# A change to a kernel

A Trainium2 kernel in raw Bass. Each change is traced through the code before it is run; then its result is given, and at the end why.

## The kernel

This version passes the check below. Parts that the changes do not touch are left out, as marked.

~~~python
from contextlib import ExitStack
import concourse.bass as bass
from concourse import mybir
ALU = mybir.AluOpType
ACT = mybir.ActivationFunctionType
AX = mybir.AxisListType
F32 = mybir.dt.float32
F16 = mybir.dt.float16
I32 = mybir.dt.int32
U32 = mybir.dt.uint32
P = 128
SLOTS = 32
UNIT_SLOTS = 24
W_TOP = 2.0 ** 9
V_TOP = 2.0 ** 10
A_TOP = 2.0 ** 10
TINY = 1e-30
EXPONENT = 0x7F800000
def units_of_slot(s):
    if s < UNIT_SLOTS:
# ... lines 21 to 26 stand in the diff
    BATCH, SEQ = x.shape
    DH = gamma.shape[0]
    H = D // DH
    INTER = w_up.shape[0]
    DC = D // P
    FT = INTER // P
    T = 512
    NB = BATCH * SEQ // T
    QUADS = H // 4
    GROUPS = 2 * INTER // 512
    GU_UNITS = GROUPS * DC
    UNITS = GU_UNITS + FT
    PARAMS = 9 * 16
    assert VOCAB == P and SEQ == 256 and D == 512 and DH == 32 and FT == 16 and T == 2 * SEQ
    x_rows = x.rearrange("(n s) t -> n (s t)", s=2)
    x_cols = x.rearrange("(n s) (c p) -> n p (s c)", s=2, p=P)
    out_rows = out.rearrange("(n s) (c p) d -> n (s c) p d", s=2, p=P)
# ... lines 44 to 46 left out
    with ctx:
# ... lines 48 to 54 left out
        att = sb("att", [P, 2, H, P], F16)
# ... lines 56 to 63 left out
        xT = sb("xT", [P, 2, DC, T], F16)
        h1 = sb("h1", [P, 2, 4, D])
        oT = sb("oT", [P, 2, QUADS, T], F16)
        prod = sb("prod", [P, 2, T])
        p16 = sb("p16", [P, 2, 4, T], F16)
        cnt = sb("cnt", [P, T])
        onehotT = sb("onehotT", [P, T], F16)
        onehot = sb("onehot", [P, 4, P], F16)
        ids_b = sb("ids_b", [P, T], I32)
        ids_c = sb("ids_c", [P, 4], I32)
        ids_f = sb("ids_f", [P, 4])
        wide = sb("wide", [P, D])
# ... lines 76 to 83 stand in the diff
        mv = sb("mv", [P, 2])
# ... lines 85 to 87 left out
        su_u = sb("su_u", [P, DC])
        su_d = sb("su_d", [P, FT])
        ws_g = sb("ws_g", [P, 2 * FT])
        ws_d = sb("ws_d", [P, DC])
        sc = sb("sc", [P, 2 * FT])
        kap = sb("kap", [P, FT])
        vn = sb("vn", [P, 16])
        gl = sb("gl", [P, 8])
        k_o, k_d = gl[:, 0:1], gl[:, 1:2]
        raw = [hid[:, 0, 0:8, :].rearrange("p a b -> p (a b)").bitcast(F32),
# ... lines 98 to 107 stand in the diff
        g32 = wgu[:, :, :, :, :].rearrange("p a b c d -> p (a b c d)").bitcast(F32)
        d32 = wd[:, :, :, :].rearrange("p a b c -> p (a b c)").bitcast(F32)
# ... lines 110 to 114 left out
        xTf = d32[:, 4608:5120]
        qk = d32[:, 5120:6144]
# ... lines 117 to 122 stand in the diff
        GATE, UP = banks[0:2], banks[2:4]
        Y = banks[0:4]
        PICK = banks[4:6]
        COUNT = banks[7]
        HEADS = [banks[6 + i][:, 0:8 * (DH + 1)].rearrange("p (i d) -> p i d", d=DH + 1) for i in range(2)]
        WOUT = banks[6:8]
        TURN, HADA = banks[0:2], banks[2:4]
# ... lines 130 to 132 left out
        emb_ss emb_n t_ready t_copied vt_ready vt_copied proj_ready tok_ready x1_ready qkv_ready
        feat_ready score_ready a_sq a_hi a_lo v_hi v_lo wo_hi wo_lo wo_scale
        wv_sq wv_ss wv_diag wo_sq pow_asked pow_given qk_turned qk_copied
        gu_ss gu_rn gu_pow gu_diag mixA_dve mixA_pool mixB_dve mixB_pool
        turned turned_copied hada_ready w_hi w_lo
        d_land0 d_land1 d_land2 d_land3 d_ss d_mix_dve d_mix_pool d_diag e_ready e_reduced
        onehotT_ready onehot_ready count_ready count_copied picked p_done ph_done pl_done
        heads_ready den_done rden_done o_done oh_done ol_done o_flipped oT_done
        wo_ready h1_done bn_done mv_done ve_done rstd_done xn_done xh_done xl_done
        flip_ready xT_done
        gate_ready up_ready silu_done a_done ah_done al_done y_ready y_done y_last_done""".split()
        S = {n: sem(n) for n in names}
# ... lines 145 to 147 left out
        def _(sp):
# ... lines 149 to 155 left out
            def gu_load(g):
                if g >= 3:
                    sp.wait_ge(S["turned"], 4 * (g - 2))
# ... lines 159 to 173 stand in the diff
                    sp.wait_ge(S["onehotT_ready"], n)
                    nc.sync.dma_start(ids_b[:, :], x_rows[bass.ds(n, 1), :].broadcast_to([P, T])).then_inc(S["ids_land"], 16)
                    sp.wait_ge(S["c_land"], 16)
# ... lines 177 to 179 left out
                for m in range(4):
                    sp.wait_ge(S["c_land"], 16)
                    if m < 3:
# ... lines 183 to 189 stand in the diff
            block_io(NB - 1, None)
            sp.wait_ge(S["stored"], 16 * 4 * NB)
            sp.wait_ge(S["h_stored"], 16)
        @block.gpsimd
        def _(pool):
            steps = [0]
            def link(ins):
                steps[0] += 1
                ins.then_inc(S["pool_step"], 1)
                pool.wait_ge(S["pool_step"], steps[0])
            link(nc.gpsimd.memset(mhalf[:, :], -0.5))
            def power(dst, src):
                return nc.gpsimd.tensor_tensor(dst, src, mhalf[:, 0:src.shape[1]], ALU.pow)
            def part(v):
                return v[:, :, 0:v.shape[2] * 5 // 8]
            def gu_mix(g, st):
                src, dst = (raw[g % 3], mixed) if st == 0 else (mixed, raw[g % 3])
                v, t = [x.rearrange("p (q a b) -> p q a b", a=2, b=P << st) for x in (src, dst)]
                if st == 0:
                    pool.wait_ge(S["gu_land%d" % (g % 3)], 16 * (g // 3 + 1))
                    if g:
                        pool.wait_ge(S["mixB_dve"], g)
                        pool.wait_ge(S["mixB_pool"], g)
                else:
                    pool.wait_ge(S["gu_rn"], g + 1)
                    pool.wait_ge(S["mixA_dve"], g + 1)
                    pool.wait_ge(S["mixA_pool"], g + 1)
                nc.gpsimd.tensor_tensor(part(t[:, :, 1, :]), part(v[:, :, 0, :]), part(v[:, :, 1, :]), ALU.subtract)\
                    .then_inc(S["mixA_pool" if st == 0 else "mixB_pool"], 1)
                if st == 1:
                    power(rn[:, 4 * g:4 * g + 4], ss[:, 4 * g:4 * g + 4]).then_inc(S["gu_pow"], 1)
# ... lines 221 to 233 left out
            power(red[:, 3:4], red[:, 2:3]).then_inc(S["wo_scale"], 1)
            gu_mix(0, 0)
# ... lines 236 to 293 stand in the diff
                    nc.gpsimd.tensor_tensor(x16[:, 1, :], wide[:, :], x16[:, 0, :], ALU.subtract)\
                        .then_inc(S["xl_done"], 1)
            def feed(b, s):
                if s < FT:
                    pool.wait_ge(S["ah_done"], FT * b + s + 1)
# ... lines 299 to 306 stand in the diff
                    attend(b + 1, s)
# ... lines 308 to 310 left out
        def _(dve):
            steps = [0]
            def link(ins):
                steps[0] += 1
                ins.then_inc(S["dve_step"], 1)
                dve.wait_ge(S["dve_step"], steps[0])
            def power_of_two(dst, src):
                return nc.vector.tensor_scalar(dst.bitcast(U32), src.bitcast(U32), EXPONENT, None, ALU.bitwise_and)
            def butterfly(t, v, done):
                k = v.shape[3] * 5 // 8
                nc.vector.tensor_tensor(t[:, :, 0, :], v[:, :, 0, :], v[:, :, 1, :], ALU.add)
                nc.vector.tensor_tensor(t[:, :, 1, k:], v[:, :, 0, k:], v[:, :, 1, k:], ALU.subtract).then_inc(done, 1)
            def gu_mix(g, st):
                src, dst = (raw[g % 3], mixed) if st == 0 else (mixed, raw[g % 3])
                v, t = [x.rearrange("p (q a b) -> p q a b", a=2, b=P << st) for x in (src, dst)]
                if st == 0:
                    dve.wait_ge(S["gu_land%d" % (g % 3)], 16 * (g // 3 + 1))
                    if g:
# ... lines 329 to 338 stand in the diff
            def gu_scale(g):
                c = slice(4 * g, 4 * g + 4)
# ... lines 341 to 352 stand in the diff
            dve.wait_ge(S["pow_given"], 1)
            nc.vector.scalar_tensor_tensor(embn, emb_s, stat[:, 1:2], nw_b, ALU.mult, ALU.mult).then_inc(S["emb_n"], 1)
            dve.wait_ge(S["wv_sq"], 4)
            nc.vector.tensor_scalar(vn[:, 0:4], vn[:, 12:16], TINY, None, ALU.max).then_inc(S["wv_ss"], 1)
            dve.wait_ge(S["wv_diag"], 1)
            link(power_of_two(vn[:, 4:8], vn[:, 4:8]))
# ... lines 359 to 365 stand in the diff
            dve.wait_ge(S["pow_given"], 2)
            nc.vector.tensor_scalar(h_tok, banks[7][:, :], stat[:, 3:4], None, ALU.mult).then_inc(S["tok_ready"], 1)
# ... lines 368 to 383 left out
            nc.vector.tensor_scalar(k_o, gl[:, 4:5], 2.0 ** -15 / V_TOP, None, ALU.mult).then_inc(S["wo_scale"], 1)
            nc.vector.memset(val[:, 0, :, DH:DH + 1], 1.0)
            nc.vector.memset(val[:, 1, :, DH:DH + 1], 0.0).then_inc(S["v_lo"], 1)
            gu_mix(0, 0)
            gu_mix(0, 1)
            dve.wait_ge(S["par_land"], PARAMS)
            dve.wait_ge(S["qkv_ready"], 1)
            def heads(v, n=2 * H):
                return v.rearrange("p (h d) -> p h d", d=DH)
            def wide_row(v, n):
                return v.rearrange("p (a d) -> p a d", a=1).broadcast_to([P, n, DH])
            for i in range(2):
                last = nc.vector.tensor_tensor(heads(qk[:, 512 * i:512 * i + 512]), heads(banks[2 + i][:, :]),
# ... lines 397 to 409 left out
            nc.vector.scalar_tensor_tensor(val[:, 1, :, 0:DH], heads(banks[4][:, :]), V_TOP, val[:, 0, :, 0:DH],
                                           ALU.mult, ALU.subtract)\
                .then_inc(S["v_lo"], 1)
# ... lines 413 to 418 stand in the diff
                                               ALU.mult, ALU.subtract).then_inc(S["wo_lo"], 1)
            att_v = att[:, :, :, :].rearrange("p l (q j) v -> p l j q v", j=4)
            for j in range(4):
                dve.wait_ge(S["a_hi"], j + 1)
                nc.vector.scalar_tensor_tensor(att_v[:, 1, j, :, :], sq[:, j, :].rearrange("p (q v) -> p q v", v=P), 32.0,
                                               att_v[:, 0, j, :, :], ALU.mult, ALU.subtract).then_inc(S["a_lo"], 1)
            link(nc.vector.tensor_scalar(su_u[:, :], su_u[:, :], W_TOP, None, ALU.mult))
            def down_bound():
                link(nc.vector.scalar_tensor_tensor(sc[:, :], inv, 1.0 / (W_TOP * D ** 0.5), ws_g[:, :], ALU.mult, ALU.mult))
                link(nc.vector.tensor_tensor(ebound, ws_g[:, 0:FT], ws_g[:, FT:2 * FT], ALU.mult))
                link(nc.vector.tensor_scalar(ebound.bitcast(U32), ebound.bitcast(U32), 0x7FFFFFFF, None, ALU.bitwise_and))
                link(nc.vector.scalar_tensor_tensor(ebound, inv[:, 0:FT], float(D), ebound, ALU.mult, ALU.mult))
                link(nc.vector.tensor_tensor(ebound, inv[:, FT:2 * FT], ebound, ALU.mult))
                link(nc.vector.tensor_scalar(ebound, ebound, TINY, None, ALU.max))
                link(nc.vector.reciprocal(ebound, ebound))
# ... lines 434 to 486 stand in the diff
                    nc.vector.scalar_tensor_tensor(wgu[:, 1, u // 4, u % 4, :], HADA[u % 2][:, :], su_u[:, u % 4:u % 4 + 1],
                                                   wgu[:, 0, u // 4, u % 4, :], ALU.mult, ALU.subtract).then_inc(S["w_lo"], 1)
                else:
                    f = u - GU_UNITS
                    nc.vector.scalar_tensor_tensor(wd[:, 1, f, :], HADA[u % 2][:, :], su_e[:, f:f + 1],
                                                   wd[:, 0, f, :], ALU.mult, ALU.subtract).then_inc(S["w_lo"], 1)
# ... lines 493 to 505 left out
            def attend(n, s):
# ... lines 507 to 515 left out
                if s in (4, 8, 12, 16):
# ... lines 517 to 529 left out
                    for k in range(2):
                        last = nc.vector.tensor_tensor(
                            wide[:, 256 * k:256 * k + 256].rearrange("p (i d) -> p i d", d=DH), HEADS[k][:, :, 0:DH],
# ... lines 533 to 540 stand in the diff
                    row = h1[:, bass.ds(n % 2, 1), m, :].rearrange("p a d -> p (a d)")
# ... lines 542 to 556 left out
            def feed(b, s):
                if s < FT:
# ... lines 559 to 563 left out
                    nc.vector.scalar_tensor_tensor(a32[:, :], UP[s % 2][:, :], kap[:, s:s + 1], sg[:, :],
                                                   ALU.mult, ALU.mult).then_inc(S["a_done"], 1)
            def finish(b, m):
                i = 4 * b + m
# ... lines 568 to 581 stand in the diff
# ... lines 582 to 584 left out
                    if s in (20, 24, 28):
# ... lines 586 to 592 stand in the diff
                finish(NB - 1, m)
        @block.scalar
        def _(act):
# ... lines 596 to 604 left out
            def square_sum(dst, src, name):
                if squares:
# ... lines 607 to 613 stand in the diff
                act.wait_ge(S["gu_land%d" % (g % 3)], 16 * (g // 3 + 1))
                for i in range(4):
                    square_sum(ss[:, 4 * g + i:4 * g + i + 1], raw[g % 3][:, 512 * i:512 * i + 512], "gu_ss")
# ... lines 617 to 623 stand in the diff
# ... lines 624 to 640 left out
            nc.scalar.dma_start(h_table, h_tok).then_inc(S["h_stored"], 16)
            for u in range(10, 16):
                small_copy(u)
# ... lines 644 to 649 stand in the diff
            for k in range(DC):
                act.wait_ge(S["t_ready"], 17 + k)
                copy(wo_t[:, 0, k, :], TURN[k % 2][:, :], scale=vn[:, k:k + 1]).then_inc(S["wo_hi"], 1)
# ... lines 653 to 662 left out
            def turn_copy(u):
                act.wait_ge(S["turned"], u + 1)
                if u >= 2:
# ... lines 666 to 672 stand in the diff
                    act.wait_ge(S["a_lo"], 4)
                    act.wait_ge(S["h_stored"], 16)
                if u < GU_UNITS:
                    copy(wgu[:, 0, u // 4, u % 4, :], HADA[u % 2][:, :], scale=su_u[:, u % 4:u % 4 + 1]).then_inc(S["w_hi"], 1)
                else:
                    f = u - GU_UNITS
                    if f == 0:
                        act.wait_ge(S["e_ready"], 3)
                    copy(wd[:, 0, f, :], HADA[u % 2][:, :], scale=su_e[:, f:f + 1]).then_inc(S["w_hi"], 1)
            def attend(n, s):
# ... lines 683 to 686 left out
                if s < H:
                    i = H * n + s
                    act.wait_ge(S["p_done"], i + 1)
# ... lines 690 to 715 stand in the diff
            def feed(b, s):
                if s < FT:
                    i = FT * b + s
                    act.wait_ge(S["gate_ready"], i + 1)
                    nc.scalar.activation(sg[:, :], GATE[s % 2][:, :], ACT.Silu, scale=sc[:, s:s + 1]).then_inc(S["silu_done"], 1)
                    act.wait_ge(S["a_done"], i + 1)
# ... lines 722 to 739 stand in the diff
                    attend(b + 1, s)
# ... lines 741 to 744 left out
        def _(pe):
            mm = nc.tensor.matmul
            def turn(bank, pieces, rights, done):
                for i in range(4):
                    if rights is None:
                        last = nc.tensor.transpose(bank[:, i * P:(i + 1) * P], pieces(i), ident)
                    else:
                        last = mm(bank[:, i * P:(i + 1) * P], pieces(i), rights(i), start=True, stop=True)
                last.then_inc(done, 1)
# ... lines 754 to 760 left out
            def small_unit(u):
                if u >= 2 and u < 18:
                    pe.wait_ge(S["t_copied"], u - 1)
                if u >= 18:
# ... lines 765 to 771 stand in the diff
# ... lines 772 to 804 left out
            def turn_unit(u):
                if u >= 2:
                    pe.wait_ge(S["turned_copied"], u - 1)
                else:
                    pe.wait_ge(S["wo_lo"], 3 + u)
                if u < GU_UNITS:
                    g, k = u // 4, u % 4
                    if k == 0:
                        pe.wait_ge(S["gu_diag"], g + 1)
# ... lines 814 to 830 stand in the diff
                    pe.wait_ge(S["w_lo"], u - 1)
                else:
                    pe.wait_ge(S["a_sq"], 4)
                mm(HADA[u % 2][:, :], hada, wt[:, u % 2, :], start=True, stop=True).then_inc(S["hada_ready"], 1)
            def attend(n, s):
                if s == 0:
# ... lines 837 to 841 left out
                    for i in range(2):
                        c = SEQ * i
# ... lines 844 to 862 stand in the diff
                        pe.wait_ge(S["count_copied"], n + 1)
                    for m in range(4):
                        for j in range(4):
                            for w, p in ((0, 0), (1, 0), (0, 1)):
                                first = m % 2 == 0 and j == 0 and w == 0 and p == 0
                                final = m % 2 == 1 and j == 3 and p == 1
# ... lines 869 to 876 stand in the diff
                        for m in range(4):
# ... lines 878 to 885 stand in the diff
                    bank = PICK[m % 2][:, :].bitcast(F16)
                    for i in range(2):
                        for k in range(DC):
# ... lines 889 to 896 stand in the diff
# ... lines 897 to 903 left out
            def feed(b, s):
# ... lines 905 to 920 left out
                else:
# ... lines 922 to 929 left out
                    for f in range(4 * part, 4 * part + 4):
                        last = split_mm(Y[m][:, :], [hid[:, l, f, c] for l in range(2)],
                                        [wd[:, l, f, :] for l in range(2)], f == 0, f == FT - 1)
                    if part == 3:
# ... lines 934 to 943 stand in the diff
# ... lines 944 to 956 left out
    ident = np.eye(P, dtype=np.float32)
# ... lines 958 to 980 left out
~~~

## The check

Each version is built for the chip and then run in the instruction-level simulator with its race detector on. The run must end, and the outputs must be finite and agree with the reference within bounds. A version can fail by a data race, a semaphore race, a deadlock, NaN or inf, wrong values, a read of memory that it has not written, or a refusal by the build. The simulator fills memory that was never written with NaN and refuses most reads of bytes that still belong to an earlier tile. The race detector takes semaphore waits and drains, with what follows from them, as order. Queue order serves between TensorE's matmuls and transposes, except in the row-tile case below; on another engine it does not order a compute instruction's write after an earlier compute instruction's read, whatever the distance. It also counts as data races, when nothing orders them, two engines on one PSUM bank and 32-partition quadrant, reads included; two matmuls from different row tiles of one tiling mode into one bank and quadrant; and two Pool instructions in which different Q7 cores both read or both write the same 16 partitions, the cores being counted from each operand's start partition. A wait on an engine's compute instruction covers its earlier compute instructions. Most reads of SBUF or PSUM bytes last written under another tensor's name are refused, padding included.

## Change 1, to the kernel above

~~~diff
--- before.py
+++ after.py
@@ -21,6 +21,14 @@
         g = s // 3
         return [[4 * g, 4 * g + 1], [4 * g + 2], [4 * g + 3]][s % 3]
     return [32 + 2 * (s - UNIT_SLOTS), 33 + 2 * (s - UNIT_SLOTS)]
+SUMS_AT = (4, 8, 12, 16)
+O_FLIP_AT = (5, 9, 13, 18)
+ROWS_AT = (18, 20, 22, 24)
+WO_AT = (19, 21, 23, 25)
+X_FLIP_AT = (22, 24, 26, 28)
+DOWN_MIX_AT = ((3, 0, 0), (4, 0, 1), (5, 0, 2), (6, 0, 3), (7, 1, 0), (8, 1, 1), (9, 1, 2), (10, 2, 0), (11, 2, 1),
+               (12, 3, 0), (13, 3, 1), (18, 1, 3), (19, 3, 2), (20, 3, 3), (21, 2, 2), (22, 2, 3))
+DOWN_SQUARES_AT = (3, 6, 9, 12)
 def tower(nc, x, emb, norm_w, proj_w, wq, wk, wv, wo, gamma, beta, su_ug, su_dp, wsc_ug, wsc_dp,
           w_up, w_gate, w_down, c_square, c_half, c_column, out):
     VOCAB, D = emb.shape
@@ -76,8 +84,8 @@
         sg = sb("sg", [P, T])
         x16 = sg[:, :].bitcast(F16).rearrange("p (l d) -> p l d", l=2)
         a32 = sb("a32", [P, T])
-        o_out = a32
         h_row = sb("h_row", [P, D])
+        o_out = [a32, a32, a32, h_row]
         o16 = h_row[:, :].bitcast(F16).rearrange("p (l d) -> p l d", l=2)
         zr = sb("zr", [P, 4, 4])
         bn = sb("bn", [P, 6])
@@ -98,10 +106,11 @@
                hid[:, 0, 8:16, :].rearrange("p a b -> p (a b)").bitcast(F32),
                hid[:, 1, 0:8, :].rearrange("p a b -> p (a b)").bitcast(F32)]
         mixed = hid[:, 1, 8:16, :].rearrange("p a b -> p (a b)").bitcast(F32)
-        down_tmp = p16[:, :, :, :].rearrange("p a b c -> p (a b c)").bitcast(F32)
         late = h1[:, 1, :, :].rearrange("p a b -> p (a b)")
         wt = late[:, 0:1024].rearrange("p (a b) -> p a b", a=2)
-        diag = late[:, 1024:1536].rearrange("p (a b) -> p a b", a=4)
+        v_diag, gu_diag, d_diag = [x.rearrange("p (a b) -> p a b", a=4) for x in
+                                   (late[:, 1024:1536], a32[:, :], prod[:, 0, :])]
+        gu_diags = [gu_diag, v_diag]
         ss, rn, rnp, inv = [late[:, 1792 + 32 * i:1824 + 32 * i] for i in range(4)]
         ebound, einv, su_e, ssd, st4, red = [late[:, 1920 + 16 * i:1936 + 16 * i] for i in range(6)]
         ident, hada = late[:, 1536:1664], late[:, 1664:1792]
@@ -117,6 +126,12 @@
         qk2 = d32[:, 6144:7168]
         gb = d32[:, 7168:7232]
         stat = d32[:, 7232:7360]
+        quarter = [d32[:, 2048 * i:2048 * i + 2048] for i in range(4)]
+        spare = xT[:, :, :, :].rearrange("p a b c -> p (a b c)").bitcast(F32)
+        down_path = [[quarter[0], quarter[1], quarter[0], quarter[1], quarter[3]],
+                     [quarter[2], quarter[1], quarter[2], quarter[1], raw[2]],
+                     [quarter[0], spare, quarter[0], quarter[1], raw[0]],
+                     [quarter[2], spare, quarter[2], quarter[1], mixed]]
         qkT = d32[:, 2048:3072]
         sq = small_raw[0]
         banks = [ctx.enter_context(nc.psum_tensor(f"bank{i}", [P, 512], F32)) for i in range(8)]
@@ -159,15 +174,29 @@
                 src = (w_gate if g < GROUPS // 2 else w_up)[512 * (g % (GROUPS // 2)):512 * (g % (GROUPS // 2)) + 512, :]
                 nc.sync.dma_start(raw[g % 3].rearrange("p (a b) -> p a b", a=4),
                                   src.rearrange("(c p) d -> p c d", p=P)).then_inc(S[f"gu_land{g % 3}"], 16)
-            for g in range(GROUPS):
+            def down_load(dt):
+                if dt == 0:
+                    sp.wait_ge(S["score_ready"], 1)
+                    sp.wait_ge(S["feat_ready"], 1)
+                    sp.wait_ge(S["v_lo"], 2)
+                    sp.wait_ge(S["h_stored"], 16)
+                if dt >= 2:
+                    for who in ("d_mix_dve", "d_mix_pool"):
+                        sp.wait_ge(S[who], 3 if dt == 2 else 7)
+                nc.sync.dma_start(down_path[dt][0], w_down[dt * P:(dt + 1) * P, :]).then_inc(S[f"d_land{dt}"], 16)
+            for g in range(3):
                 gu_load(g)
-                if g == 2:
-                    nc.sync.dma_start(ids_b[:, :], x_rows[0:1, :].broadcast_to([P, T])).then_inc(S["ids_land"], 16)
-                    nc.sync.dma_start(ids_c[:, :], x_cols[0, :, :]).then_inc(S["idc_land"], 16)
-            for dt, group in enumerate((5, 6, 7, 7)):
-                sp.wait_ge(S["turned"], 4 * (group + 1))
-                dst = [raw[2], raw[0], raw[1], mixed][dt]
-                nc.sync.dma_start(dst, w_down[dt * P:(dt + 1) * P, :]).then_inc(S[f"d_land{dt}"], 16)
+            nc.sync.dma_start(ids_b[:, :], x_rows[0:1, :].broadcast_to([P, T])).then_inc(S["ids_land"], 16)
+            nc.sync.dma_start(ids_c[:, :], x_cols[0, :, :]).then_inc(S["idc_land"], 16)
+            down_load(0)
+            down_load(1)
+            gu_load(3)
+            gu_load(4)
+            down_load(2)
+            gu_load(5)
+            down_load(3)
+            gu_load(6)
+            gu_load(7)
             def block_io(b, n):
                 if n is not None:
                     sp.wait_ge(S["c_land"], 16)
@@ -183,7 +212,7 @@
                         sp.wait_ge(S["y_done"], 3 * b + m + 1)
                     else:
                         sp.wait_ge(S["y_last_done"], b + 1)
-                    nc.sync.dma_start(out_rows[bass.ds(b, 1), m, :, :].rearrange("a p d -> (a p) d"), o_out[:, :])\
+                    nc.sync.dma_start(out_rows[bass.ds(b, 1), m, :, :].rearrange("a p d -> (a p) d"), o_out[m][:, :])\
                         .then_inc(S["stored"], 16)
             with sp.Fori(0, NB - 1) as b:
                 block_io(b, b + 1)
@@ -236,58 +265,63 @@
             gu_mix(0, 1)
             pool.wait_ge(S["pow_asked"], 4)
             power(stat[:, 96:128], stat[:, 64:96]).then_inc(S["pow_given"], 1)
-            def down_mix(dt):
-                pool.wait_ge(S[f"d_land{dt}"], 16)
-                pool.wait_ge(S["d_ss"], 4 * dt + 4)
-                pool.wait_ge(S["heads_ready"], QUADS)
-                pool.wait_ge(S["pl_done"], H)
-                bufs = [[raw[2], raw[0], raw[1], mixed][dt], down_tmp]
-                for st in range(4):
-                    k = 4 * dt + st
-                    if k:
-                        pool.wait_ge(S["d_mix_dve"], k)
-                        pool.wait_ge(S["d_mix_pool"], k)
-                    a, c = [bufs[(st + i) % 2].rearrange("p (q a b) -> p q a b", a=2, b=P << st) for i in (0, 1)]
-                    nc.gpsimd.tensor_tensor(part(c[:, :, 1, :]), part(a[:, :, 0, :]), part(a[:, :, 1, :]), ALU.subtract)\
-                        .then_inc(S["d_mix_pool"], 1)
-            def down_scale():
-                pool.wait_ge(S["e_ready"], 1)
-                link(nc.gpsimd.partition_all_reduce(red[:, 4:5], st4[:, 8:9], P, bass.bass_isa.ReduceOp.add))
-                nc.gpsimd.partition_all_reduce(red[:, 5:6], st4[:, 9:10], P, bass.bass_isa.ReduceOp.max)\
-                    .then_inc(S["e_reduced"], 1)
-                pool.wait_ge(S["e_ready"], 2)
-                power(red[:, 7:8], red[:, 6:7]).then_inc(S["e_reduced"], 1)
+            gu_mix(1, 0)
+            def down_mix(k):
+                _, dt, st = DOWN_MIX_AT[k]
+                if st == 0:
+                    pool.wait_ge(S[f"d_land{dt}"], 16)
+                if st == 1:
+                    pool.wait_ge(S["d_ss"], 4 * dt + 4)
+                if k:
+                    pool.wait_ge(S["d_mix_dve"], k)
+                    pool.wait_ge(S["d_mix_pool"], k)
+                if k >= 11:
+                    pool.wait_ge(S["turned"], 4 * (7 if (dt, st) == (2, 3) else 6))
+                if (dt, st) == (3, 3):
+                    pool.wait_ge(S["mixB_dve"], GROUPS)
+                    pool.wait_ge(S["mixB_pool"], GROUPS)
+                a, c = [x.rearrange("p (q a b) -> p q a b", a=2, b=P << st) for x in down_path[dt][st:st + 2]]
+                nc.gpsimd.tensor_tensor(part(c[:, :, 1, :]), part(a[:, :, 0, :]), part(a[:, :, 1, :]), ALU.subtract)\
+                    .then_inc(S["d_mix_pool"], 1)
+            def down_scale(step):
+                if step == 0:
+                    pool.wait_ge(S["e_ready"], 1)
+                    link(nc.gpsimd.partition_all_reduce(red[:, 4:5], st4[:, 8:9], P, bass.bass_isa.ReduceOp.add))
+                    nc.gpsimd.partition_all_reduce(red[:, 5:6], st4[:, 9:10], P, bass.bass_isa.ReduceOp.max)\
+                        .then_inc(S["e_reduced"], 1)
+                else:
+                    pool.wait_ge(S["e_ready"], 2)
+                    power(red[:, 7:8], red[:, 6:7]).then_inc(S["e_reduced"], 1)
             def prepare(s):
-                g = s // 3 + 1
-                if g < GROUPS and s % 3 < 2:
-                    gu_mix(g, s % 3)
-                if s in (21, 23):
-                    down_mix((s - 21) // 2)
-                if s == UNIT_SLOTS:
-                    down_mix(2)
-                    down_mix(3)
-                    down_scale()
+                g, step = (s + 1) // 3 + 1, (s + 1) % 3
+                if g < GROUPS and step < 2:
+                    gu_mix(g, step)
+                for k in range(len(DOWN_MIX_AT)):
+                    if DOWN_MIX_AT[k][0] == s:
+                        down_mix(k)
+                if s in (21, 22):
+                    down_scale(s - 21)
             def attend(n, s):
                 if s < H:
                     h = s
                     pool.wait_ge(S["ph_done"], H * n + h + 1)
                     nc.gpsimd.tensor_tensor(p16[:, 1, h % 4, :], prod[:, h % 2, :], p16[:, 0, h % 4, :], ALU.subtract)\
                         .then_inc(S["pl_done"], 1)
-                if s in (4, 8, 12, 16):
-                    q = s // 4 - 1
+                if s in SUMS_AT:
+                    q = SUMS_AT.index(s)
                     pool.wait_ge(S["oh_done"], QUADS * n + q + 1)
                     nc.gpsimd.tensor_tensor(o16[:, 1, :], wide[:, :], o16[:, 0, :], ALU.subtract)\
                         .then_inc(S["ol_done"], 1)
-                if s in (17, 19, 21, 23):
-                    m = (s - 17) // 2
+                if s in ROWS_AT:
+                    m = ROWS_AT.index(s)
                     pool.wait_ge(S["h_stored"], 16)
                     pool.wait_ge(S["o_flipped"], QUADS * n + QUADS)
                     pool.wait_ge(S["h1_done"], 4 * n + m)
                     nc.gpsimd.indirect_dma_start(h_row[:, :], None, h_table,
                                                  bass.IndirectOffsetOnAxis(ids_c[:, m:m + 1].bitcast(U32), axis=0))\
                         .then_inc(S["hrow_land"], 16)
-                if s in (18, 20, 22, 24):
-                    m = (s - 18) // 2
+                if s in WO_AT:
+                    m = WO_AT.index(s)
                     pool.wait_ge(S["ve_done"], 4 * n + m + 1)
                     power(rstd[:, :], ve[:, :]).then_inc(S["rstd_done"], 1)
                     pool.wait_ge(S["xh_done"], 4 * n + m + 1)
@@ -299,8 +333,8 @@
                     nc.gpsimd.tensor_tensor(hid[:, 1, s, :], a32[:, :], hid[:, 0, s, :], ALU.subtract)\
                         .then_inc(S["al_done"], 1)
             for s in range(SLOTS):
+                attend(0, s)
                 prepare(s)
-                attend(0, s)
             with pool.Fori(0, NB - 1) as b:
                 for s in range(SLOTS):
                     feed(b, s)
@@ -329,10 +363,10 @@
                         dve.wait_ge(S["mixB_dve"], g)
                         dve.wait_ge(S["mixB_pool"], g)
                     butterfly(t, v, S["mixA_dve"])
+                else:
                     c = slice(4 * g, 4 * g + 4)
                     dve.wait_ge(S["gu_ss"], 4 * g + 4)
                     nc.vector.tensor_scalar(ss[:, c], ss[:, c], TINY, None, ALU.max).then_inc(S["gu_rn"], 1)
-                else:
                     dve.wait_ge(S["mixA_dve"], g + 1)
                     dve.wait_ge(S["mixA_pool"], g + 1)
                     butterfly(t, v, S["mixB_dve"])
@@ -341,12 +375,12 @@
                 dve.wait_ge(S["gu_pow"], g + 1)
                 link(power_of_two(rnp[:, c], rn[:, c]))
                 nc.vector.reciprocal(inv[:, c], rnp[:, c])
-                if g:
-                    dve.wait_ge(S["turned"], 4 * g)
-                else:
+                if g > 1:
+                    dve.wait_ge(S["turned"], 4 * (g - 1))
+                elif g == 1:
                     dve.wait_ge(S["t_ready"], 16)
                 for i in range(4):
-                    last = nc.vector.tensor_scalar(diag[:, i, :], ident, rnp[:, 4 * g + i:4 * g + i + 1], None, ALU.mult)
+                    last = nc.vector.tensor_scalar(gu_diags[g % 2][:, i, :], ident, rnp[:, 4 * g + i:4 * g + i + 1], None, ALU.mult)
                 last.then_inc(S["gu_diag"], 1)
             dve.wait_ge(S["emb_ss"], 1)
             nc.vector.tensor_scalar(stat[:, 0:1], stat[:, 10:11], 1.0 / D, 1e-6, ALU.mult, ALU.add).then_inc(S["pow_asked"], 1)
@@ -359,7 +393,7 @@
             link(nc.vector.reciprocal(vn[:, 8:12], vn[:, 4:8]))
             dve.wait_ge(S["c_land"], 16)
             for rt in range(DC):
-                last = nc.vector.tensor_scalar(diag[:, rt, :], ident, vn[:, 4 + rt:5 + rt], None, ALU.mult)
+                last = nc.vector.tensor_scalar(v_diag[:, rt, :], ident, vn[:, 4 + rt:5 + rt], None, ALU.mult)
             last.then_inc(S["wv_diag"], 1)
             dve.wait_ge(S["emb_ss"], 2)
             nc.vector.tensor_scalar(stat[:, 2:3], stat[:, 11:12], 1.0 / D, 1e-6, ALU.mult, ALU.add).then_inc(S["pow_asked"], 1)
@@ -413,6 +447,7 @@
             dve.wait_ge(S["pow_given"], 4)
             nc.vector.tensor_tensor(heads(qk2), heads(qk), per_head(stat[:, 96:128]), ALU.mult).then_inc(S["feat_ready"], 1)
             gu_scale(0)
+            gu_mix(1, 0)
             for k in range(DC):
                 dve.wait_ge(S["wo_hi"], k + 1)
                 nc.vector.scalar_tensor_tensor(wo_t[:, 1, k, :], TURN[k % 2][:, :], vn[:, k:k + 1], wo_t[:, 0, k, :],
@@ -434,53 +469,60 @@
                 link(power_of_two(ebound, ebound))
                 link(nc.vector.reciprocal(einv, ebound))
                 link(nc.vector.scalar_tensor_tensor(kap[:, :], ebound, 2.0 ** 15, sc[:, FT:2 * FT], ALU.mult, ALU.mult))
-            def down_mix(dt):
-                dve.wait_ge(S[f"d_land{dt}"], 16)
-                dve.wait_ge(S["d_ss"], 4 * dt + 4)
-                dve.wait_ge(S["heads_ready"], QUADS)
-                dve.wait_ge(S["pl_done"], H)
-                bufs = [[raw[2], raw[0], raw[1], mixed][dt], down_tmp]
-                for st in range(4):
-                    k = 4 * dt + st
-                    if k:
-                        dve.wait_ge(S["d_mix_dve"], k)
-                        dve.wait_ge(S["d_mix_pool"], k)
-                    a, c = [bufs[(st + i) % 2].rearrange("p (q a b) -> p q a b", a=2, b=P << st) for i in (0, 1)]
-                    butterfly(c, a, S["d_mix_dve"])
-            def down_scale():
-                link(nc.vector.reduce_sum(st4[:, 12:16], ssd.rearrange("p (a b) -> p a b", b=4), AX.X))
-                for _ in range(2):
-                    link(nc.vector.tensor_tensor(st4[:, 12:16], st4[:, 12:16], ws_d[:, :], ALU.mult))
-                nc.vector.reduce_sum(st4[:, 8:9], st4[:, 12:16], AX.X)
-                nc.vector.reduce_max(st4[:, 9:10], einv, AX.X).then_inc(S["e_ready"], 1)
-                dve.wait_ge(S["turned"], GU_UNITS)
-                for i in range(4):
-                    last = nc.vector.tensor_scalar(diag[:, i, :], ident, ws_d[:, i:i + 1], None, ALU.mult)
-                last.then_inc(S["d_diag"], 1)
-                dve.wait_ge(S["e_reduced"], 1)
-                link(nc.vector.tensor_tensor(red[:, 6:7], red[:, 5:6], red[:, 5:6], ALU.mult))
-                nc.vector.scalar_tensor_tensor(red[:, 6:7], red[:, 4:5], TINY, red[:, 6:7], ALU.max, ALU.mult)\
-                    .then_inc(S["e_ready"], 1)
-                dve.wait_ge(S["e_reduced"], 2)
-                link(power_of_two(gl[:, 3:4], red[:, 7:8]))
-                link(nc.vector.tensor_scalar(einv, einv, gl[:, 3:4], 2.0 ** 9, ALU.mult, ALU.mult))
-                link(nc.vector.tensor_tensor(su_e, einv, su_d[:, :], ALU.mult))
-                link(nc.vector.reciprocal(gl[:, 5:6], gl[:, 3:4]))
-                nc.vector.tensor_scalar(k_d, gl[:, 5:6], 2.0 ** -24 / INTER ** 0.5, None, ALU.mult).then_inc(S["e_ready"], 1)
+            def down_mix(k):
+                _, dt, st = DOWN_MIX_AT[k]
+                if st == 0:
+                    dve.wait_ge(S[f"d_land{dt}"], 16)
+                if st == 1:
+                    dve.wait_ge(S["d_ss"], 4 * dt + 4)
+                if k:
+                    dve.wait_ge(S["d_mix_dve"], k)
+                    dve.wait_ge(S["d_mix_pool"], k)
+                if k >= 11:
+                    dve.wait_ge(S["turned"], 4 * (7 if (dt, st) == (2, 3) else 6))
+                if (dt, st) == (3, 3):
+                    dve.wait_ge(S["mixB_dve"], GROUPS)
+                    dve.wait_ge(S["mixB_pool"], GROUPS)
+                a, c = [x.rearrange("p (q a b) -> p q a b", a=2, b=P << st) for x in down_path[dt][st:st + 2]]
+                butterfly(c, a, S["d_mix_dve"])
+            def down_scale(step):
+                if step == 0:
+                    dve.wait_ge(S["d_ss"], 4 * DC)
+                    link(nc.vector.reduce_sum(st4[:, 12:16], ssd.rearrange("p (a b) -> p a b", b=4), AX.X))
+                    for _ in range(2):
+                        link(nc.vector.tensor_tensor(st4[:, 12:16], st4[:, 12:16], ws_d[:, :], ALU.mult))
+                    nc.vector.reduce_sum(st4[:, 8:9], st4[:, 12:16], AX.X)
+                    nc.vector.reduce_max(st4[:, 9:10], einv, AX.X).then_inc(S["e_ready"], 1)
+                    dve.wait_ge(S["pl_done"], H)
+                    for i in range(4):
+                        last = nc.vector.tensor_scalar(d_diag[:, i, :], ident, ws_d[:, i:i + 1], None, ALU.mult)
+                    last.then_inc(S["d_diag"], 1)
+                elif step == 1:
+                    dve.wait_ge(S["e_reduced"], 1)
+                    link(nc.vector.tensor_tensor(red[:, 6:7], red[:, 5:6], red[:, 5:6], ALU.mult))
+                    nc.vector.scalar_tensor_tensor(red[:, 6:7], red[:, 4:5], TINY, red[:, 6:7], ALU.max, ALU.mult)\
+                        .then_inc(S["e_ready"], 1)
+                else:
+                    dve.wait_ge(S["e_reduced"], 2)
+                    link(power_of_two(gl[:, 3:4], red[:, 7:8]))
+                    link(nc.vector.tensor_scalar(einv, einv, gl[:, 3:4], 2.0 ** 9, ALU.mult, ALU.mult))
+                    link(nc.vector.tensor_tensor(su_e, einv, su_d[:, :], ALU.mult))
+                    link(nc.vector.reciprocal(gl[:, 5:6], gl[:, 3:4]))
+                    nc.vector.tensor_scalar(k_d, gl[:, 5:6], 2.0 ** -24 / INTER ** 0.5, None, ALU.mult).then_inc(S["e_ready"], 1)
             def prepare(s):
-                g = s // 3 + 1
+                g, step = (s + 1) // 3 + 1, (s + 1) % 3
                 if g < GROUPS:
-                    if s % 3 < 2:
-                        gu_mix(g, s % 3)
+                    if step < 2:
+                        gu_mix(g, step)
                     else:
                         gu_scale(g)
-                if s in (21, 23):
-                    down_mix((s - 21) // 2)
-                if s == UNIT_SLOTS:
+                for k in range(len(DOWN_MIX_AT)):
+                    if DOWN_MIX_AT[k][0] == s:
+                        down_mix(k)
+                if s == 20:
                     down_bound()
-                    down_mix(2)
-                    down_mix(3)
-                    down_scale()
+                if s in (21, 22, 23):
+                    down_scale(s - 21)
             def unit(u):
                 dve.wait_ge(S["w_hi"], u + 1)
                 if u < GU_UNITS:
@@ -533,8 +575,8 @@
                             zr[:, 2 * k:2 * k + 2, :].rearrange("p m (h a) -> p (m h) a", a=1).broadcast_to([P, 8, DH]),
                             ALU.mult)
                     last.then_inc(S["o_done"], 1)
-                if s in (18, 20, 22, 24):
-                    m = (s - 18) // 2
+                if s in WO_AT:
+                    m = WO_AT.index(s)
                     i = 4 * n + m
                     dve.wait_ge(S["wo_ready"], i + 1)
                     dve.wait_ge(S["hrow_land"], 16 * (i + 1))
@@ -568,14 +610,16 @@
                 dve.wait_ge(S["y_ready"], i + 1)
                 if m:
                     dve.wait_ge(S["stored"], 16 * i)
-                nc.vector.scalar_tensor_tensor(o_out[:, :], Y[m][:, :], k_d,
+                nc.vector.scalar_tensor_tensor(o_out[m][:, :], Y[m][:, :], k_d,
                                                h1[:, bass.ds(b % 2, 1), m, :].rearrange("p a d -> p (a d)"),
                                                ALU.mult, ALU.add).then_inc(S["y_done" if m < 3 else "y_last_done"], 1)
             ids(0)
             for s in range(SLOTS):
+                attend(0, s)
+                us = units_of_slot(s)
+                unit(us[0])
                 prepare(s)
-                attend(0, s)
-                for u in units_of_slot(s):
+                for u in us[1:]:
                     unit(u)
             with dve.Fori(0, NB - 1) as b:
                 for s in range(SLOTS):
@@ -586,7 +630,6 @@
                         finish(b, (s - 20) // 4)
                     attend(b + 1, s)
                 finish(b, 3)
-                dve.wait_ge(S["stored"], 64 * b + 64)
             for s in range(SLOTS):
                 feed(NB - 1, s)
             for m in range(4):
@@ -607,7 +650,7 @@
                     act.wait_ge(S[squares["last"]], squares[squares["last"]])
                 squares[name] = squares.get(name, 0) + 1
                 squares["last"] = name
-                nc.scalar.activation(a32[:, :], src, ACT.Square, accum_out=dst).then_inc(S[name], 1)
+                nc.scalar.activation(sg[:, :], src, ACT.Square, accum_out=dst).then_inc(S[name], 1)
             def copy(dst, src, **kw):
                 return nc.scalar.activation(dst, src, ACT.Copy, **kw)
             def gu_squares(g):
@@ -617,7 +660,7 @@
             def down_squares(dt):
                 act.wait_ge(S[f"d_land{dt}"], 16)
                 for i in range(4):
-                    src = [raw[2], raw[0], raw[1], mixed][dt]
+                    src = down_path[dt][0]
                     square_sum(ssd[:, 4 * dt + i:4 * dt + i + 1], src[:, 512 * i:512 * i + 512], "d_ss")
             act.wait_ge(S["e_land"], 32)
             square_sum(stat[:, 10:11], emb_s, "emb_ss")
@@ -644,6 +687,7 @@
             act.wait_ge(S["vt_ready"], 2)
             copy(xTf, banks[6][:, :]).then_inc(S["vt_copied"], 1)
             gu_squares(0)
+            gu_squares(1)
             act.wait_ge(S["qkv_ready"], 1)
             copy(val[:, 0, :, 0:DH], banks[4][:, :].rearrange("p (h d) -> p h d", d=DH), scale=V_TOP).then_inc(S["v_hi"], 1)
             act.wait_ge(S["wo_scale"], 5)
@@ -666,7 +710,7 @@
                     act.wait_ge(S["hada_ready"], u - 1)
                 copy(wt[:, u % 2, :], TURN[u % 2][:, :]).then_inc(S["turned_copied"], 1)
             def unit(u):
-                if u + 1 < UNITS and u + 1 != GU_UNITS:
+                if u + 1 < UNITS:
                     turn_copy(u + 1)
                 act.wait_ge(S["hada_ready"], u + 1)
                 if u == 0:
@@ -690,26 +734,28 @@
                     if s % 4 == 0:
                         act.wait_ge(S["heads_ready"], QUADS * n + s // 4)
                     copy(p16[:, 0, s % 4, :], prod[:, s % 2, :]).then_inc(S["ph_done"], 1)
-                if s in (4, 8, 12, 16):
-                    q = s // 4 - 1
+                if s in SUMS_AT:
+                    q = SUMS_AT.index(s)
                     act.wait_ge(S["o_done"], QUADS * n + q + 1)
+                    if q == 0 and not isinstance(n, int):
+                        act.wait_ge(S["stored"], 64 * n)
                     copy(o16[:, 0, :], wide[:, :]).then_inc(S["oh_done"], 1)
-                if s in (5, 9, 13, 17):
-                    q = (s - 5) // 4
+                if s in O_FLIP_AT:
+                    q = O_FLIP_AT.index(s)
                     act.wait_ge(S["o_flipped"], QUADS * n + q + 1)
                     if q == 0:
                         act.wait_ge(S["wo_ready"], 4 * n)
                     copy(oT[:, :, q, :], banks[6][:, :].bitcast(F16).rearrange("p (l t) -> p l t", l=2))\
                         .then_inc(S["oT_done"], 1)
-                if s in (20, 22, 24, 26):
-                    m = (s - 20) // 2
+                if s in X_FLIP_AT:
+                    m = X_FLIP_AT.index(s)
                     act.wait_ge(S["flip_ready"], 4 * n + m + 1)
-                    if s == 20:
+                    if m == 0:
                         act.wait_ge(S["up_ready"], FT * n)
                     copy(xT[:, :, :, m * P:(m + 1) * P],
                          PICK[m % 2][:, :].bitcast(F16).rearrange("p (l k t) -> p l k t", l=2, t=P)).then_inc(S["xT_done"], 1)
-                if s in (18, 20, 22, 24):
-                    m = (s - 18) // 2
+                if s in WO_AT:
+                    m = WO_AT.index(s)
                     act.wait_ge(S["xn_done"], 4 * n + m + 1)
                     act.wait_ge(S["flip_ready"], 4 * n + m)
                     copy(x16[:, 0, :], wide[:, :]).then_inc(S["xh_done"], 1)
@@ -722,18 +768,18 @@
                     copy(hid[:, 0, s, :], a32[:, :]).then_inc(S["ah_done"], 1)
             turn_copy(0)
             for s in range(SLOTS):
-                if s < UNIT_SLOTS and s % 3 == 0 and s // 3 + 1 < GROUPS:
-                    gu_squares(s // 3 + 1)
-                if s in (21, 23):
-                    down_squares((s - 21) // 2)
-                if s == UNIT_SLOTS:
-                    down_squares(2)
-                    down_squares(3)
+                us = units_of_slot(s)
+                unit(us[0])
+                if s == WO_AT[0]:
+                    act.wait_ge(S["d_ss"], 4 * DC)
+                    act.wait_ge(S["gu_ss"], 4 * GROUPS)
                 attend(0, s)
-                if s == UNIT_SLOTS:
-                    turn_copy(GU_UNITS)
-                for u in units_of_slot(s):
+                for u in us[1:]:
                     unit(u)
+                if s % 3 == 2 and (s + 1) // 3 + 1 < GROUPS:
+                    gu_squares((s + 1) // 3 + 1)
+                if s in DOWN_SQUARES_AT:
+                    down_squares(DOWN_SQUARES_AT.index(s))
             with act.Fori(0, NB - 1) as b:
                 for s in range(SLOTS):
                     feed(b, s)
@@ -765,7 +811,7 @@
                     pe.wait_ge(S["wo_lo"], u - 17)
                 w = small_raw[u // 4]
                 k = u % 4
-                r = (lambda i: diag[:, i, :]) if u // 4 == 3 else None
+                r = (lambda i: v_diag[:, i, :]) if u // 4 == 3 else None
                 turn(TURN[u % 2], lambda i: w[:, i, k * P:(k + 1) * P], r, S["t_ready"])
             pe.wait_ge(S["p_land"], 16)
             for u in range(4):
@@ -814,17 +860,17 @@
                         pe.wait_ge(S["mixB_dve"], g + 1)
                         pe.wait_ge(S["mixB_pool"], g + 1)
                     turn(TURN[u % 2], lambda i: raw[g % 3][:, 512 * i + k * P:512 * i + (k + 1) * P],
-                         lambda i: diag[:, i, :], S["turned"])
+                         lambda i: gu_diags[g % 2][:, i, :], S["turned"])
                 else:
                     f = u - GU_UNITS
                     if f == 0:
                         pe.wait_ge(S["d_diag"], 1)
                         pe.wait_ge(S["d_mix_dve"], 16)
                         pe.wait_ge(S["d_mix_pool"], 16)
-                    turn(TURN[u % 2], lambda i: [raw[2], raw[0], raw[1], mixed][i][:, f * P:(f + 1) * P],
-                         lambda i: diag[:, i, :], S["turned"])
+                    turn(TURN[u % 2], lambda i: down_path[i][-1][:, f * P:(f + 1) * P],
+                         lambda i: d_diag[:, i, :], S["turned"])
             def unit(u):
-                if u + 1 < UNITS and u + 1 != GU_UNITS:
+                if u + 1 < UNITS:
                     turn_unit(u + 1)
                 pe.wait_ge(S["turned_copied"], u + 1)
                 if u >= 2:
@@ -844,19 +890,19 @@
                         mm(COUNT[:, c:c + SEQ], onehot[:, 2 * i, :], cum0, start=True, stop=False)
                         last = mm(COUNT[:, c + P:c + SEQ], onehot[:, 2 * i + 1, :], cum1, start=False, stop=True)
                     last.then_inc(S["count_ready"], 1)
-                if s < H:
-                    i = H * n + s
-                    if s == 0:
+                for h in (0, 1) if s == 0 else (s + 1,) if s + 1 < H else ():
+                    i = H * n + h
+                    if h == 0:
                         pe.wait_ge(S["onehotT_ready"], n + 1)
                         pe.wait_ge(S["a_lo"], 4)
-                    if s < 2:
+                    if h < 2:
                         pe.wait_ge(S["xT_done"], 4 * n)
                     if not (isinstance(n, int) and i < 2):
                         pe.wait_ge(S["p_done"], i - 1)
-                    mm(PICK[s % 2][:, :], att[:, 0, s, :], onehotT[:, :], start=True, stop=False)
-                    mm(PICK[s % 2][:, :], att[:, 1, s, :], onehotT[:, :], start=False, stop=True).then_inc(S["picked"], 1)
-                if s in (4, 8, 12, 16):
-                    q = s // 4 - 1
+                    mm(PICK[h % 2][:, :], att[:, 0, h, :], onehotT[:, :], start=True, stop=False)
+                    mm(PICK[h % 2][:, :], att[:, 1, h, :], onehotT[:, :], start=False, stop=True).then_inc(S["picked"], 1)
+                if s in SUMS_AT:
+                    q = SUMS_AT.index(s)
                     pe.wait_ge(S["pl_done"], H * n + 4 * q + 4)
                     pe.wait_ge(S["oT_done"], QUADS * n + q)
                     if q == 0:
@@ -869,8 +915,8 @@
                                 last = mm(HEADS[m // 2][:, 4 * (m % 2) + j, :], p16[:, p, j, m * P:(m + 1) * P],
                                           val[:, w, 4 * q + j, :], start=first, stop=final, skip_group_check=True)
                     last.then_inc(S["heads_ready"], 1)
-                if s in (5, 9, 13, 17):
-                    q = (s - 5) // 4
+                if s in O_FLIP_AT:
+                    q = O_FLIP_AT.index(s)
                     pe.wait_ge(S["ol_done"], QUADS * n + q + 1)
                     bank = banks[6][:, :].bitcast(F16)
                     for l in range(2):
@@ -878,8 +924,8 @@
                             c = (4 * l + m) * P
                             last = nc.tensor.transpose(bank[:, c:c + P], o16[:, l, m * P:(m + 1) * P], ident16)
                     last.then_inc(S["o_flipped"], 1)
-                if s in (20, 22, 24, 26):
-                    m = (s - 20) // 2
+                if s in X_FLIP_AT:
+                    m = X_FLIP_AT.index(s)
                     pe.wait_ge(S["xl_done"], 4 * n + m + 1)
                     if m >= 2:
                         pe.wait_ge(S["xT_done"], 4 * n + m - 1)
@@ -889,8 +935,8 @@
                             c = (DC * i + k) * P
                             last = nc.tensor.transpose(bank[:, c:c + P], x16[:, i, k * P:(k + 1) * P], ident16)
                     last.then_inc(S["flip_ready"], 1)
-                if s in (18, 20, 22, 24):
-                    m = (s - 18) // 2
+                if s in WO_AT:
+                    m = WO_AT.index(s)
                     if m == 0:
                         pe.wait_ge(S["oT_done"], QUADS * n + QUADS)
                         pe.wait_ge(S["wo_lo"], 4)
@@ -934,10 +980,10 @@
                         last.then_inc(S["y_ready"], 1)
             turn_unit(0)
             for s in range(SLOTS):
+                us = units_of_slot(s)
+                unit(us[0])
                 attend(0, s)
-                if s == UNIT_SLOTS:
-                    turn_unit(GU_UNITS)
-                for u in units_of_slot(s):
+                for u in us[1:]:
                     unit(u)
             with pe.Fori(0, NB - 1) as b:
                 for s in range(SLOTS):
~~~

### Trace

1. Hunks in order.
 - Slot tables: SUMS_AT, O_FLIP_AT, ROWS_AT, WO_AT, X_FLIP_AT, DOWN_MIX_AT, DOWN_SQUARES_AT.
 - o_out becomes [a32, a32, a32, h_row]; o16 stays a view of h_row.
 - down_tmp goes; gu_diag moves to a32, v_diag keeps late[1024:1536], d_diag takes prod[:, 0, :].
 - quarter, spare and down_path: w_down staging in d32 (wd), xT, raw and mixed.
 - SP: load order, down_load waits, store from o_out[m].
 - Pool and DVE: gu_mix(1, 0) early, down_mix per step, down_scale in steps, prepare shifted by one slot.
 - DVE: gu_rn moves to stage 1; gu_scale picks between two diagonals; finish writes o_out[m]; the wait on stored at the loop end goes.
 - ACT: squares write sg; a new wait on stored in attend; unit order changes.
 - PE: picks run one slot ahead; unit(us[0]) comes before attend.

2. Load order. Does SP stall the prologue? gu_load(3) waits turned 4 and gu_load(4) waits turned 8. down_load(2) waits both mix counters at 3, that is k = 0..2, slots 3 to 5. gu_load(5) waits turned 12; PE's turn_unit(11) runs inside unit(10), slot 7. down_load(3) waits 7 mixes, k = 6 at slot 9. gu_load(6) waits turned 16, slot 10, and its mix stage 0 is at s = 14. No wait here points forward.

3. down_path aliasing. dt 0 goes q0, q1, q0, q1, q3, so q0 is last read by st 2 (k = 2); down_load(2) into q0 asks for count 3. dt 1 last reads q2 at st 2 (k = 6); down_load(3) asks for 7. dt 1's st 2 result stays in q1 from slot 9 to slot 18; in between dt 2 writes spare and q0, dt 3 writes spare and q2. dt 3's spare write (slot 12) follows dt 2's spare read (slot 11), ordered by the d_mix waits on k. q1 is then used at slots 19, 20, 21 and 22, again each after count k. raw[2] at k = 11 waits turned 24, which covers group 5; raw[0] at (2, 3) waits 28, covering group 6; mixed at (3, 3) waits mixB of GROUPS. The path holds.

4. wd over quarter[3]. quarter[3] starts at fp32 column 6144, which is wd[:, 1, 8]. The DVE write for f covers quarter[3] blocks 2(f−8) and 2(f−8)+1; for f = 8 these are blocks 0 and 1, for f = 15 blocks 14 and 15. PE's turn of block f comes before hada_ready for f, so these blocks have already been read. No fault.

5. Diagonals. gu_scale(0) writes a32, which no printed square writes any more. Group 1 writes v_diag after t_ready 16, past small units 12 to 15. Group g > 1 waits turned 4(g−1), exactly the last unit of group g−2. turn_unit(4), in PE slot 2, needs gu_diag 2, which DVE's gu_scale(1) gives in slot 1 after unit(2); unit(2) needs nothing from group 1. At the end, gu_scale(7) is at s = 19 and turn_unit(28) is in PE slot 20. d_diag waits pl_done H before overwriting prod[:, 0, :].

6. sg as the square scratch. x16 aliases sg and is first written by ACT at slot 19. Does anything order that write after the squares? `act.wait_ge(S["d_ss"], 4 * DC)` and `act.wait_ge(S["gu_ss"], 4 * GROUPS)` stand before attend(0, 19). The last gu_squares, group 7, is issued at slot 17 and the last down_squares at slot 12, so both waits can be met.

7. h_row as output 3. finish(b, 3) writes h_row after slot 31; its DMA then reads it. The next writer of those bytes is ACT's o16[:, 0, :] copy at SUMS_AT slot 4 of the next trip. The removed line was `dve.wait_ge(S["stored"], 64 * b + 64)` at the end of trip b. Its replacement, in ACT's attend, is:
`if q == 0 and not isinstance(n, int): act.wait_ge(S["stored"], 64 * n)`.
Is the number right? The ACT loop calls `attend(b + 1, s)`, so n = b + 1. In the prologue n = 0 is an int and the wait is skipped. In trip b = 0, slot 4, n is an expression worth 1, and the wait is stored ≥ 64.

8. What stored holds then. Each output store adds 16: the final SP wait is 16·4·NB, and finish waits 16·i with i = 4b + m. Hence 64 means all four stores of block 0. In trip b = 0 those come from `finish(b, (s - 20) // 4)` at DVE slots 20, 24 and 28 and from `finish(b, 3)` after slot 31, in the same trip. At ACT's slot 4 of trip 0 no store has been issued, so stored is 0. In general, at slot 4 of trip b only blocks 0..b−1 can be complete, at most 64b, against the 64(b+1) asked. The bytes guarded come from block b−1, for which 64·(n−1) would be the count; the wait names one block further on.

9. Can stored reach 64 with ACT stopped there? Follow the printed lines in trip 0. The instruction behind the wait is `copy(o16[:, 0, :], wide[:, :]).then_inc(S["oh_done"], 1)`. Pool at slot 4 waits `oh_done` ≥ QUADS·1 + 0 + 1 = 5; the prologue left it at 4, so Pool stops and ol_done stays at 4. PE at O_FLIP_AT slot 5 waits `ol_done` ≥ 5 and stops. y_ready for block 0 comes from PE's feed in the later slots, beyond the s < FT branch (the slot formula is left out), with `part == 3` ending the f = 0..15 sum. That sum reads hid[:, 0, f, :] for f up to 15, which ACT's own feed(0, 15) writes, eleven slots past the stalled one. DVE's finish(0, 0) waits `y_ready` ≥ 1, SP's store waits `y_done` ≥ 1, and stored stays at 0. Cycle: ACT on stored, SP on y_done, DVE on y_ready, PE on ol_done, Pool on oh_done, ACT.

10. Could the loop be empty? Trips number NB − 1, and BATCH is not printed. The loop and the parity of h1 by b % 2 point to several blocks.

11. Remaining places. The PE pick for slot 0 covers h = 0 and 1, then h = s + 1, and waits p_done ≥ i − 1; at h = 2, slot 1, that is the pick of h = 0 consumed in slot 0, so no stall. Waits moved with gu_rn still precede Pool's power. finish(b, 3) on h_row follows DVE's slot 25 read, with the ve_done to rstd_done round trip through Pool between them.

12. Weighing. The prologue's new aliases each close on a counted wait. The wait of step 7 asks in trip b for stores that the same trip makes later, and the circular wait is met on every schedule in the first loop trip. The forecast is a hang, with the remaining doubt resting on NB and on lines left out.

Verdict before the run: it deadlocks (chance of passing: 4 in 100).

### Result

The version failed with a data race.

~~~text
RaceCondition: Single-core race (core 0)
READ(su_u) without proper synchronization with prior op WRITE(su_u) which is DVE instruction #58, but this READ is only synchronized with DVE instructions through #57.
Prior Instruction I-733 : DVE TensorScalarPtr out=[dt.float32@su_u_set:[[4, 128], [1, 4]]] in=[dt.float32@su_u_set:[[4, 128], [1, 4]], 512] op0=AluOpType.mult reverse0=False op1=AluOpType.bypass reverse1=False apply_transpose=False is_tensor_scalar_addr=False is_scalar_tensor_tensor=False is_tensor_tensor_scan=False negate_second_output=False  update:S[dve_step]++1
Current Instruction I-1856 : ACT Activation wait:S[h_stored]>=16 out=[dt.float16@wgu_set:[[32768, 128], [1, 512]]] in=[dt.float32@bank2_set:[[512, 128], [1, 512]], 0, dt.float32@su_u_set:[[4, 128], [1, 1]], 0] func=ActivationFunctionType.Copy  update:S[w_hi]++1
~~~

## Trying a fix

ACT I-1856, `unit(0)`'s `wgu` copy, reads `su_u` ordered only through DVE #57; I-733, DVE #58, multiplies `su_u` by `W_TOP`. That `link` follows the last `a_lo` increment, which ACT waits for, and signals only `dve_step`. ACT's change to `unit(us[0])` before `attend(0, s)` lost the cover of `p_done`. Multiplying before the `a_lo` loop lets the existing wait cover it.

Two hangs lie behind. Steps 7 to 9 found the `stored` count; block b-1 needs `64 * n - 64`. And ACT's slot 21 waits `flip_ready` 1 before `unit(29)`, which makes `turned_copied` 31. PE's slot 22 needs 31 in `unit(30)` before its flip. Slots 25 and 26 repeat this. Flips at 21, 23, 25, 27 precede the next row's overwrite.

~~~diff
--- before.py
+++ after.py
@@ -26,5 +26,5 @@
 ROWS_AT = (18, 20, 22, 24)
 WO_AT = (19, 21, 23, 25)
-X_FLIP_AT = (22, 24, 26, 28)
+X_FLIP_AT = (21, 23, 25, 27)
 DOWN_MIX_AT = ((3, 0, 0), (4, 0, 1), (5, 0, 2), (6, 0, 3), (7, 1, 0), (8, 1, 1), (9, 1, 2), (10, 2, 0), (11, 2, 1),
                (12, 3, 0), (13, 3, 1), (18, 1, 3), (19, 3, 2), (20, 3, 3), (21, 2, 2), (22, 2, 3))
@@ -454,9 +454,9 @@
                                                ALU.mult, ALU.subtract).then_inc(S["wo_lo"], 1)
             att_v = att[:, :, :, :].rearrange("p l (q j) v -> p l j q v", j=4)
+            link(nc.vector.tensor_scalar(su_u[:, :], su_u[:, :], W_TOP, None, ALU.mult))
             for j in range(4):
                 dve.wait_ge(S["a_hi"], j + 1)
                 nc.vector.scalar_tensor_tensor(att_v[:, 1, j, :, :], sq[:, j, :].rearrange("p (q v) -> p q v", v=P), 32.0,
                                                att_v[:, 0, j, :, :], ALU.mult, ALU.subtract).then_inc(S["a_lo"], 1)
-            link(nc.vector.tensor_scalar(su_u[:, :], su_u[:, :], W_TOP, None, ALU.mult))
             def down_bound():
                 link(nc.vector.scalar_tensor_tensor(sc[:, :], inv, 1.0 / (W_TOP * D ** 0.5), ws_g[:, :], ALU.mult, ALU.mult))
@@ -739,5 +739,5 @@
                     act.wait_ge(S["o_done"], QUADS * n + q + 1)
                     if q == 0 and not isinstance(n, int):
-                        act.wait_ge(S["stored"], 64 * n)
+                        act.wait_ge(S["stored"], 64 * n - 64)
                     copy(o16[:, 0, :], wide[:, :]).then_inc(S["oh_done"], 1)
                 if s in O_FLIP_AT:
~~~

The fourth `a_lo` now follows the `su_u` write, whose parameters landed earlier. Each flip again precedes the next `x16` copy in the same `attend`, and `stored` asks only for blocks already finished, 0 in the first trip. No tile grows. The remaining risk is another ordering lost by running units before `attend`, or a reuse of staging bytes whose guard stands in left-out lines; the printed chains close. Chance of passing: 66 in 100.

The patched version passed the check.

The pass bears out the cure for the race: the fourth `a_lo` increment now stands behind the scaling. It does not show that either hang was real, since no run tested the `stored` or flip hunk alone; both rest on printed lines. The program was not run on a chip. The patch gives up the flips' later slots. That `p_done` gave the lost cover is a guess: its increment is in left-out lines. PE's move may count as well: before the change `pe.wait_ge(S["onehotT_ready"], n + 1)` in `attend(0, 0)` stood before `unit(0)`, so ACT's wait on `hada_ready` could have carried the same order. The increment of `onehotT_ready` is left out too.

## Why change 1 failed

The Trainium skill's architecture overview gives the rule: engines are ordered only by semaphores, and unsynchronised access is a real hazard. Before the change `act.wait_ge(S["p_done"], i + 1)` stood before `unit(0)`. It likely covered the scaling, although the increment of `p_done` is not printed, because a wait on a compute instruction covers the engine's earlier compute instructions. On a chip ACT could read the unscaled `su_u`, 512 times too small.

The trace in hindsight. No step visited the place. Step 1 noted "unit order changes" and the trace never returned to it; step 12 then wrote "The prologue's new aliases each close on a counted wait", looking only at buffers that moved. `su_u` did not move; a wait ahead of its reader did. Listing what ACT passes within `unit(0)` before the first copy with `scale=su_u[...]` gives `turned`, `hada_ready`, `a_lo` 4 and `h_stored`, and the printed DVE code shows the scaling right after the `a_lo` loop.

Steps 7 to 10 followed a second fault. Their arithmetic recounts: at n = b + 1 the wait asks for 64(b + 1), while at most 64b can have been stored. The printed lines support a hang in the first loop trip, but no run shows it. The patched version waits for `64 * n - 64`. The ranking in step 12 still failed: the race lies in the prologue, before the loop begins.

The new slot tables were listed in step 1 and `X_FLIP_AT` was never set against `WO_AT`. By the printed lines ACT's wait on `flip_ready` in slot 21 needs a flip that PE issues in slot 22, behind a unit that needs ACT again. That hang would also lie in the prologue; no run shows it either. It would stop the kernel before the loop, so step 12's "met on every schedule in the first loop trip" does not hold by the printed lines.

To carry over. When a change reorders calls on an engine, list for each call moved forward every wait that used to precede it, those that held through another engine included. Then check that each operand it reads, per-partition scales included, is still ordered after its last write, and each operand it writes after the earlier reads and writes of those bytes.
